# A change to a kernel

A Trainium2 kernel in Tile for eight cores. Each change is traced through the code before it is run; then its result is given, and at the end why.

## The inputs

From the reference program:

~~~python
kernel_name = 'mk_seq_postln_d1_jaxref_r8_9094c1'
~~~

The reference program's inputs, by name, type and shape, before any split over the cores:

~~~text
L0_attn_x: bfloat16 [2, 512, 512]
L0_attn_in_proj_w: bfloat16 [18560, 512]
L0_attn_conv_w: bfloat16 [10240, 1, 4]
L0_attn_conv_b: bfloat16 [10240]
L0_attn_dt_bias: bfloat16 [128]
L0_attn_A_log: bfloat16 [128]
L0_attn_D: bfloat16 [128]
L0_attn_norm_w: bfloat16 [8192]
L0_attn_out_proj_w: bfloat16 [512, 8192]
L0_ffn_lora_A: bfloat16 [8, 16, 512]
L0_ffn_lora_B: bfloat16 [8, 512, 16]
L0_ffn_W: bfloat16 [512, 512]
L0_ffn_bias: bfloat16 [512]
L0_ffn_lora_weights: bfloat16 [8]
~~~

## The kernel

This version passes the check below. Lines that stand in the diff are not repeated here, as marked.

~~~python
import numpy as np
import concourse.bass as bass
import concourse.tile as tile
from concourse import mybir
BF = mybir.dt.bfloat16
F32 = mybir.dt.float32
ALU = mybir.AluOpType
ACT = mybir.ActivationFunctionType
GROUPS = [list(range(8))]
SH = ("core_a", "core_b", "hbm")
# ... lines 11 to 17 stand in the diff
        "L0_attn_A_log": (SH,),
        "L0_attn_D": (SH,),
        "L0_attn_norm_w": (SH,),
        "L0_attn_out_proj_w": (None, SH),
    }
# ... lines 23 to 30 stand in the diff
    isl = t < 3
    iss = (t >= 3) & (t < 6)
    isn = t >= 6
    m = np.zeros((128, 16), np.float32)
    m[:, 0] = -np.isin(t, [1, 2, 4, 5, 7]).astype(np.float32)
    m[:, 1] = -np.isin(t, [2, 5]).astype(np.float32)
    for jj in range(4):
        m[:, 2 + jj] = isl * (j == jj)
# ... lines 39 to 45 stand in the diff
    sp = np.arange(32)
    ml = np.where(((kk[:, None] < 31) & (kk[:, None] < sp[None, :])) | (kk[:, None] == 31), -1e30, 0.0).astype(np.float32)
# ... lines 48 to 54 stand in the diff
    x = ins["L0_attn_x"]
# ... lines 56 to 63 stand in the diff
        wk = es.enter_context(tc.sbuf_pool(name="work", bufs=2))
        ps = es.enter_context(tc.psum_pool(name="ps", bufs=8))
# ... lines 66 to 107 stand in the diff
            for g in range(2):
                nc.gpsimd.dma_start(
# ... lines 110 to 165 stand in the diff
            )
            na = wk.tile([128, 4, 16], F32, name="na", bufs=1)
            nc.vector.scalar_tensor_tensor(out=na[:], in0=r[:], scalar=-1.0, in1=r[:], op0=ALU.mult, op1=ALU.min)
            nc.scalar.activation(na[:], na[:], ACT.Exp)
            nc.scalar.activation(na[:], na[:], ACT.Ln, bias=1.0)
            dt = cp.tile([128, 4, 16], F32, name=f"dt{b}")
            nc.vector.scalar_tensor_tensor(out=dt[:], in0=r[:], scalar=0.0, in1=na[:], op0=ALU.max, op1=ALU.add)
            nc.vector.tensor_scalar(out=dt[:], in0=dt[:], scalar1=100.0, scalar2=0.0, op0=ALU.min, op1=ALU.max)
            ln = wk.tile([128, 4, 16], F32, name="ln", bufs=1)
            nc.vector.tensor_scalar(out=ln[:], in0=dt[:], scalar1=1e-18, scalar2=None, op0=ALU.max)
            nc.scalar.activation(ln[:], ln[:], ACT.Ln)
            dtA = wk.tile([128, 4, 16], F32, name="dtA", bufs=1)
# ... lines 178 to 219 stand in the diff
                nc.vector.tensor_scalar(
# ... lines 221 to 229 stand in the diff
            bks = [bank() for _ in range(4)]
            for i in range(4):
                for q in range(4):
                    nc.tensor.matmul(
                        bks[q][32 * i:32 * i + 32, :].rearrange("p (h l) -> p h l", l=128),
                        mskb[32 * q:32 * q + 32, 0:32],
                        mskb[32 * q:32 * q + 32, 128 - 32 * i:256 - 32 * i].unsqueeze(1).to_broadcast([32, 4, 128]),
                        start=True, stop=False, tile_position=(32 * q, 32 * i), skip_group_check=True,
                    )
            for q in range(4):
                rr = slice(32 * q, 32 * q + 32)
                nc.tensor.matmul(bks[q][:], s["s1"][rr, 128 * z:128 * z + 128], s["mv"][rr, z].rearrange("p j l -> p (j l)"), start=False, stop=True, tile_position=(32 * q, 0), skip_group_check=True)
# ... lines 242 to 249 stand in the diff
            p_ = bank()
            for kt in range(4):
                nc.tensor.matmul(p_[:], lhs(kt), xT[:, kt, 512 * b:512 * b + 512], start=kt == 0, stop=kt == 3)
            k = slot[0] % NP
# ... lines 254 to 265 stand in the diff
            for k in range(4):
                for i in range(4):
                    for j in range(4):
                        nc.tensor.matmul(
                            os_[i][32 * j:32 * j + 32, :],
                            dgw[32 * i:32 * i + 32, 16 * g + 4 * j + k, :],
                            preR[32 * i:32 * i + 32, pres[(b, g, j)], 1 + k:513 + k],
                            start=k == 0, stop=k == 3, tile_position=(32 * i, 32 * j),
                        )
            for i in range(4):
                blk = 4 * g + i
                nc.scalar.activation(xcm[:, blk, bs:bs + 512], os_[i][:], ACT.Silu, bias=smf[:, CB + blk:CB + blk + 1])
                nc.sync.dma_start_transpose(out=xtm[:, b, :, 128 * blk:128 * blk + 128], in_=xcm[:, blk, bs:bs + 512])
        def scale_D(b):
            for blk in range(8):
                sl = xcm[:, blk, 512 * b:512 * b + 512]
                nc.vector.tensor_scalar(out=sl, in0=sl, scalar1=smf[:, DD + blk:DD + blk + 1], scalar2=None, op0=ALU.mult)
        def conv_bc(b):
            bs = 512 * b
            for q, dst in enumerate((bcm, ccm)):
                o_ = bank()
                for k in range(4):
                    nc.tensor.matmul(o_[:], dgb[:, 4 * q + k, :], preR[:, pres[(b, "bc", q)], 1 + k:513 + k], start=k == 0, stop=k == 3)
                nc.scalar.activation(dst[:, bs:bs + 512], o_[:], ACT.Silu, bias=smf[:, CBB + q:CBB + q + 1])
            nc.sync.dma_start_transpose(out=btm[:, b], in_=bcm[:, bs:bs + 512])
        def gate(b, blks):
            bs = 512 * b
            for blk in blks:
                p_ = bank()
                for kt in range(4):
# ... lines 296 to 307 stand in the diff
            e = s["E"][z]
            pS = bank()
            nc.tensor.matmul(pS[:, 0:128], bcm[:, c0:c0 + 128], ccm[:, c0:c0 + 128], start=True, stop=True)
            S = wk.tile([128, 128], BF, name="S")
            nc.scalar.copy(S[:], pS[:, 0:128])
# ... lines 313 to 337 stand in the diff
                o_ = nprev[:, 512 * hf:512 * hf + 512]
# ... lines 339 to 351 stand in the diff
                    blk = 4 * hf + pr
                    for t in range(2):
                        h = 2 * blk + t
                        nc.tensor.matmul(
                            pY[64 * t:64 * t + 64, 128 * pr:128 * pr + 128], xtm[:, b, z, 64 * h:64 * h + 64], M[:, h, :],
                            start=True, stop=z == 0, tile_position=(0, 64 * t),
                        )
                    if z > 0:
                        for t in range(2):
                            h = 2 * blk + t
                            nc.tensor.matmul(
# ... lines 363 to 395 stand in the diff
            mvr = wk.tile([P, 2], F32, name="mvr")
# ... lines 397 to 441 stand in the diff
            for o in range(4):
# ... lines 443 to 544 stand in the diff
~~~

## The check

Each version is built for the chip and then run in the instruction-level simulator with its race detector on. The run must end, and the outputs must be finite and agree with the reference within bounds. A version can fail by a data race, a semaphore race, a deadlock, NaN or inf, wrong values, a read of memory that it has not written, or a refusal by the build. The simulator fills memory that was never written with NaN and refuses most reads of bytes that still belong to an earlier tile. Tile gives a tile its slot at its first write; tiles of one tag take their slots in the order in which the code first writes them, while other ready work may be reordered; a deadlock over slots is found when the kernel is built. The race detector takes semaphore waits and drains, with what follows from them, as order. Queue order serves between TensorE's matmuls and transposes, except in the row-tile case below; on another engine it does not order a compute instruction's write after an earlier compute instruction's read, whatever the distance. It also counts as data races, when nothing orders them, two engines on one PSUM bank and 32-partition quadrant, reads included; two matmuls from different row tiles of one tiling mode into one bank and quadrant; and two Pool instructions in which different Q7 cores both read or both write the same 16 partitions, the cores being counted from each operand's start partition. A wait on an engine's compute instruction covers its earlier compute instructions. Most reads of SBUF or PSUM bytes last written under another tensor's name are refused, padding included.

## Change 1, to the kernel above

~~~diff
--- before.py
+++ after.py
@@ -11,7 +11,9 @@
 NH = 16
 CH = 1024
 NE = 8
-NP = 13
+K1 = 8
+K2 = 10
+NP = 14
 def input_shard_spec():
     return {
         "L0_attn_dt_bias": (SH,),
@@ -23,8 +25,6 @@
 def _consts():
     k = np.arange(128)
     tri = (k[:, None] <= k[None, :]).astype(np.float32)
-    strict = (k[:, None] > k[None, :]).astype(np.float32)
-    ones = np.ones((128, 128), np.float32)
     ident = np.eye(128, dtype=np.float32)
     t = (k % 32) // 4
     j = k % 4
@@ -39,7 +39,6 @@
         m[:, 6 + jj] = (~isl) * (j == jj)
     m[:, 10] = -1.0 * iss + 1.0 * isn
     m[:, 11] = 1.0 * isl
-    m[:, 12] = 1.0 * isn
     i32 = np.zeros((128, 32), np.float32)
     i32[k, k % 32] = 1.0
     kk = k % 32
@@ -48,7 +47,9 @@
     mr = np.zeros((128, 224), np.float32)
     mr[:, 0:96] = (kk == 31)[:, None]
     mr[:, 96:128] = (kk[:, None] == sp[None, :]) & (kk < 31)[:, None]
-    return np.concatenate([tri, strict, ones, ident, i32, m, ml, mr], axis=1)
+    f = np.concatenate([tri, ident, m], axis=1)
+    b = np.concatenate([ident, i32, ml, mr], axis=1).astype(mybir.dt.np(BF))
+    return f, b
 def kernel(tc, ins, outs):
     nc = tc.nc
     out = outs[0]
@@ -56,8 +57,9 @@
     w_in = ins["L0_attn_in_proj_w"]
     conv_w = ins["L0_attn_conv_w"]
     conv_b = ins["L0_attn_conv_b"]
-    cdram = nc.inline_tensor(_consts(), name="ssd_consts")
-    NCST = 128 * 4 + 32 + 16 + 256
+    cf, cb = _consts()
+    cdram = nc.inline_tensor(cf, name="ssd_consts")
+    bdram = nc.inline_tensor(cb, name="ssd_consts_b")
     from contextlib import ExitStack
     with ExitStack() as es:
         cp = es.enter_context(tc.sbuf_pool(name="persist", bufs=1))
@@ -66,42 +68,52 @@
         dr = es.enter_context(tc.tile_pool(name="dram", bufs=1, space=bass.MemoryType.DRAM))
         def bank(dt=F32, cols=512, p=128):
             return ps.tile([p, cols], dt, name="bk", tag="bk")
-        pid = nc.partition_id()
-        cst = cp.tile([128, NCST], F32, name="cst")
-        nc.scalar.dma_start(out=cst[:], in_=cdram[:, :])
-        tri = cst[:, 0:128]
-        strict = cst[:, 128:256]
-        ones = cst[:, 256:384]
-        ident = cst[:, 384:512]
-        i32f = cst[:, 512:544]
-        msk = cst[:, 544:560]
+        def k1(shape, dt, name):
+            return wk.tile(shape, dt, name=name, tag="k1", bufs=K1)
+        def k2(shape, dt, name):
+            return wk.tile(shape, dt, name=name, tag="k2", bufs=K2)
+        es.enter_context(
+            tc.manual_schedule(
+                engines={mybir.EngineType.PE, mybir.EngineType.Activation, mybir.EngineType.DVE, mybir.EngineType.Pool}
+            )
+        )
         xT = cp.tile([128, 4, 1024], BF, name="xT")
         xf = x[:, :, :].flatten_outer_dims()
+        def tload(o, i, eng=None):
+            (eng or nc.sync).dma_start_transpose(out=o, in_=i)
+        tload(xT[:, :, 0:512], xf[0:512, :])
+        pid = nc.partition_id()
         wdtT = cp.tile([128, 4, 16], BF, name="wdtT")
         whP = cp.tile([128, 4, 2, 4, 4, 32], BF, name="whP")
         wgT = cp.tile([128, 4, 1024], BF, name="wgT")
         wbT = cp.tile([128, 4, 128], BF, name="wbT")
         wcT = cp.tile([128, 4, 128], BF, name="wcT")
         wfT = cp.tile([128, 4, 512], BF, name="wfT")
-        def tload(o, i):
-            nc.sync.dma_start_transpose(out=o, in_=i)
         whT = cp.tile([128, 4, 1024], BF, name="whT", tag="wT")
-        def whload(c):
-            tload(whT[:, :, 256 * c:256 * c + 256], w_in[bass.ds(pid * 1024 + (8192 + 256 * c), 256), :])
-        def whperm(g):
-            for kt in range(4):
-                nc.vector.tensor_copy(whP[:, kt, g], whT[:, kt, 512 * g:512 * g + 512].rearrange("p (i j r) -> p j i r", i=4, j=4))
-        tload(xT[:, :, 0:512], xf[0:512, :])
+        cst = cp.tile([128, 272], F32, name="cst")
+        cstb = cp.tile([128, 416], BF, name="cstb")
+        for c in range(4):
+            tload(whT[:, :, 256 * c:256 * c + 256], w_in[bass.ds(pid * 1024 + (8192 + 256 * c), 256), :], nc.scalar)
         tload(wdtT[:], w_in[bass.ds(pid * 16 + 18432, 16), :])
-        whload(0)
-        whload(1)
+        nc.sync.dma_start(out=cst[:], in_=cdram[:, :])
+        nc.sync.dma_start(out=cstb[:], in_=bdram[:, :])
         tload(xT[:, :, 512:1024], xf[512:1024, :])
-        whload(2)
-        whload(3)
         tload(wbT[:], w_in[bass.ds(pid * 128 + 16384, 128), :])
         tload(wcT[:], w_in[bass.ds(pid * 128 + 17408, 128), :])
         for c in range(4):
             tload(wgT[:, :, 256 * c:256 * c + 256], w_in[bass.ds(pid * 1024 + (256 * c), 256), :])
+        tri = cst[:, 0:128]
+        ident = cst[:, 128:256]
+        msk = cst[:, 256:272]
+        identb = cstb[:, 0:128]
+        i32b = cstb[:, 128:160]
+        mskb = cstb[:, 160:416]
+        def whperm(g):
+            for kt in range(4):
+                nc.vector.tensor_copy(whP[:, kt, g], whT[:, kt, 512 * g:512 * g + 512].rearrange("p (i j r) -> p j i r", i=4, j=4))
+        hb = cp.tile([128, 32], BF, name="hb")
+        nc.gpsimd.dma_start(out=hb[:, 0:16], in_=ins["L0_attn_dt_bias"][:].partition_broadcast(128))
+        nc.gpsimd.dma_start(out=hb[:, 16:32], in_=ins["L0_attn_A_log"][:].partition_broadcast(128))
         sm = cp.tile([128, 66], BF, name="sm")
         CB, DD, NW, WP, CBB, WB = 0, 8, 16, 24, 56, 58
         for i in range(4):
@@ -110,56 +122,60 @@
                     out=sm[32 * i:32 * i + 32, WP + 16 * g:WP + 16 * g + 16].rearrange("r (j k) -> r j k", k=4),
                     in_=conv_w[bass.ds(pid * 1024 + (512 * g + 128 * i), 128), 0, :].rearrange("(j r) k -> r j k", r=32),
                 )
-        nc.scalar.dma_start(out=sm[:, CB:CB + 8], in_=conv_b[bass.ds(pid * 1024, 1024)].rearrange("(b p) -> p b", p=128), allow_slow_non_contiguous=True)
+        for q, base in enumerate((8192, 9216)):
+            nc.gpsimd.dma_start(out=sm[:, CBB + q:CBB + q + 1], in_=conv_b[bass.ds(pid * 128 + base, 128)].unsqueeze(1), allow_slow_non_contiguous=True)
+            nc.gpsimd.dma_start(out=sm[:, WB + 4 * q:WB + 4 * q + 4], in_=conv_w[bass.ds(pid * 128 + base, 128), 0, :])
+        nc.gpsimd.dma_start(out=sm[:, CB:CB + 8], in_=conv_b[bass.ds(pid * 1024, 1024)].rearrange("(b p) -> p b", p=128), allow_slow_non_contiguous=True)
         for h in range(2):
-            nc.scalar.dma_start(
+            nc.gpsimd.dma_start(
                 out=sm[64 * h:64 * h + 64, DD:DD + 8],
                 in_=ins["L0_attn_D"][:].rearrange("(b t) -> t b", t=2)[h, :].partition_broadcast(64),
                 allow_slow_non_contiguous=True,
             )
-        nc.scalar.dma_start(out=sm[:, NW:NW + 8], in_=ins["L0_attn_norm_w"][:].rearrange("(b p) -> p b", p=128), allow_slow_non_contiguous=True)
-        for q, base in enumerate((8192, 9216)):
-            nc.scalar.dma_start(out=sm[:, CBB + q:CBB + q + 1], in_=conv_b[bass.ds(pid * 128 + base, 128)].unsqueeze(1), allow_slow_non_contiguous=True)
-            nc.scalar.dma_start(out=sm[:, WB + 4 * q:WB + 4 * q + 4], in_=conv_w[bass.ds(pid * 128 + base, 128), 0, :])
-        smf = cp.tile([128, 66], F32, name="smf")
-        nc.vector.tensor_copy(smf[:], sm[:])
-        hb = cp.tile([128, 32], BF, name="hb")
-        nc.gpsimd.dma_start(out=hb[:, 0:16], in_=ins["L0_attn_dt_bias"][:].partition_broadcast(128))
-        nc.gpsimd.dma_start(out=hb[:, 16:32], in_=ins["L0_attn_A_log"][:].partition_broadcast(128))
+        nc.gpsimd.dma_start(out=sm[:, NW:NW + 8], in_=ins["L0_attn_norm_w"][:].rearrange("(b p) -> p b", p=128), allow_slow_non_contiguous=True)
+        preR = cp.tile([128, NP, 516], BF, name="preR")
+        nc.vector.memset(preR[:, :, 0:4], 0.0)
+        onesb = cp.tile([128, 128], BF, name="onesb")
+        nc.vector.memset(onesb[:], 1.0)
+        onesf = cp.tile([128, 128], F32, name="onesf")
+        nc.vector.memset(onesf[:], 1.0)
+        strict = cp.tile([128, 128], F32, name="strict")
         expA = cp.tile([128, 16], F32, name="expA")
         nc.scalar.preload_act_table_set("natural_log_exp_and_others")
         nc.scalar.activation(expA[:], hb[:, 16:32], ACT.Exp)
-        identb = cp.tile([128, 128], BF, name="identb")
-        nc.vector.tensor_copy(identb[:], ident)
-        i32b = cp.tile([128, 32], BF, name="i32b")
-        nc.vector.tensor_copy(i32b[:], i32f)
-        mskb = cp.tile([128, 256], BF, name="mskb")
-        nc.vector.tensor_copy(mskb[:], cst[:, 560:816])
+        smf = cp.tile([128, 66], F32, name="smf")
         dgw = cp.tile([128, 32, 32], BF, name="dgw")
-        nc.vector.tensor_tensor(
-            out=dgw[:],
-            in0=i32b[:].unsqueeze(1).to_broadcast([128, 32, 32]),
-            in1=sm[:, WP:WP + 32].unsqueeze(2).to_broadcast([128, 32, 32]),
-            op=ALU.mult,
-        )
         dgb = cp.tile([128, 8, 128], BF, name="dgb")
-        for q in range(8):
-            nc.vector.tensor_scalar(out=dgb[:, q, :], in0=identb[:], scalar1=smf[:, WB + q:WB + q + 1], scalar2=None, op0=ALU.mult)
+        def conv_consts():
+            nc.vector.tensor_copy(smf[:], sm[:])
+            nc.vector.tensor_tensor(
+                out=dgw[:],
+                in0=i32b.unsqueeze(1).to_broadcast([128, 32, 32]),
+                in1=sm[:, WP:WP + 32].unsqueeze(2).to_broadcast([128, 32, 32]),
+                op=ALU.mult,
+            )
+            for q in range(8):
+                nc.vector.tensor_scalar(out=dgb[:, q, :], in0=identb, scalar1=smf[:, WB + q:WB + q + 1], scalar2=None, op0=ALU.mult)
         xcm = cp.tile([128, 8, 1024], BF, name="xcm")
         xtm = cp.tile([128, 2, 4, 1024], BF, name="xtm")
         sg = cp.tile([128, 8, 1024], BF, name="sg")
         bcm = cp.tile([128, 1024], BF, name="bcm")
         ccm = cp.tile([128, 1024], BF, name="ccm")
         btm = cp.tile([128, 2, 4, 128], BF, name="btm")
-        dram_eA = [dr.tile([4, 16, 128], BF, name=f"eAd{b}") for b in range(2)]
+        dram_eA = [dr.tile([16, 512], BF, name=f"eAd{b}") for b in range(2)]
         st = {}
-        def dt_path(b):
+        def dt_a(b):
+            s = st[b] = dict(E={})
             pd = bank()
             for z in range(4):
                 for kt in range(4):
                     nc.tensor.matmul(
                         pd[:, 16 * z:16 * z + 16], xT[:, kt, 512 * b + 128 * z:512 * b + 128 * z + 128], wdtT[:, kt, :], start=kt == 0, stop=kt == 3
                     )
+            arep = k2([128, 16, 8, 4], F32, "arep")
+            lrep = k2([128, 16, 8, 4], F32, "lrep")
+            nc.vector.memset(arep[:, :, 6:8, :], 0.0)
+            nc.vector.memset(lrep[:, :, 0:6, :], 0.0)
             r = wk.tile([128, 4, 16], F32, name="r", bufs=1)
             nc.vector.tensor_tensor(
                 out=r[:], in0=pd[:, 0:64].rearrange("p (z h) -> p z h", h=16), in1=hb[:, 0:16].unsqueeze(1).to_broadcast([128, 4, 16]), op=ALU.add
@@ -178,42 +194,39 @@
             nc.vector.scalar_tensor_tensor(
                 out=dtA[:], in0=dt[:], scalar=-1.0, in1=expA[:].unsqueeze(1).to_broadcast([128, 4, 16]), op0=ALU.mult, op1=ALU.mult
             )
-            arep = wk.tile([128, 16, 8, 4], F32, name="arep", bufs=1)
-            lrep = wk.tile([128, 16, 8, 4], F32, name="lrep", bufs=1)
-            nc.vector.memset(arep[:, :, 6:8, :], 0.0)
-            nc.gpsimd.memset(lrep[:, :, 0:6, :], 0.0)
             nc.vector.tensor_copy(arep[:, :, 0:6, :], dtA[:].rearrange("p z (q j) -> p (z q) j", j=4).unsqueeze(2).to_broadcast([128, 16, 6, 4]))
             nc.vector.tensor_copy(lrep[:, :, 6:8, :], ln[:].rearrange("p z (q j) -> p (z q) j", j=4).unsqueeze(2).to_broadcast([128, 16, 2, 4]))
+            s.update(dt=dt, dtA=dtA, arep=arep, lrep=lrep)
+        def dt_b1(b):
+            s = st[b]
             pv = bank()
-            af = arep[:].rearrange("p a t j -> p (a t j)")
-            lf = lrep[:].rearrange("p a t j -> p (a t j)")
+            af = s["arep"][:].rearrange("p a t j -> p (a t j)")
+            lf = s["lrep"][:].rearrange("p a t j -> p (a t j)")
             for z in range(4):
                 nc.tensor.matmul(pv[:, 128 * z:128 * z + 128], af[:, 128 * z:128 * z + 128], tri, start=True, stop=False)
                 nc.tensor.matmul(pv[:, 128 * z:128 * z + 128], lf[:, 128 * z:128 * z + 128], ident, start=False, stop=True)
             pw = bank()
-            dtAf = dtA[:].rearrange("p z h -> p (z h)")
-            nc.tensor.matmul(pw[:, 0:64], strict, dtAf, start=True, stop=True)
-            nc.tensor.matmul(pw[:, 64:128], ones, dtAf, start=True, stop=True)
+            dtAf = s["dtA"][:].rearrange("p z h -> p (z h)")
+            nc.tensor.matmul(pw[:, 0:64], strict[:], dtAf, start=True, stop=True)
+            nc.tensor.matmul(pw[:, 64:128], onesf[:], dtAf, start=True, stop=True)
+            ear = k1([128, 512], BF, "ear")
+            nc.scalar.activation(ear[:], pv[:], ACT.Exp)
+            nc.sync.dma_start(
+                out=dram_eA[b][:, :].rearrange("(q h) l -> q h l", h=4), in_=ear[:].rearrange("(q t) l -> q t l", t=32)[:, 0:4, :]
+            )
             ew = wk.tile([128, 128], F32, name="ew", bufs=1)
             nc.scalar.activation(ew[:], pw[:, 0:128], ACT.Exp)
-            w = cp.tile([128, 4, 16], BF, name=f"w{b}")
-            nc.vector.tensor_tensor(out=w[:], in0=ew[:, 0:64].rearrange("p (z h) -> p z h", h=16), in1=dt[:], op=ALU.mult)
-            dcy = cp.tile([128, 4, 16], F32, name=f"dcy{b}")
-            nc.vector.tensor_copy(dcy[:], ew[:, 64:128].rearrange("p (z h) -> p z h", h=16))
-            ear = wk.tile([128, 512], BF, name="ear", bufs=1)
-            nc.scalar.activation(ear[:], pv[:], ACT.Exp)
-            for q in range(4):
-                nc.scalar.dma_start(
-                    out=dram_eA[b][:, 4 * q:4 * q + 4, :].rearrange("z h l -> h z l"),
-                    in_=ear[32 * q:32 * q + 4, :].rearrange("h (z l) -> h z l", l=128),
-                )
-            hi = wk.tile([128, 512], BF, name="hi", bufs=1)
+            s.update(pv=pv, ew=ew)
+        def dt_b2(b):
+            s = st[b]
+            pv, ew = s["pv"], s["ew"]
+            hi = k1([128, 512], BF, "hi")
             nc.vector.tensor_copy(hi[:], pv[:])
-            r1 = wk.tile([128, 512], F32, name="r1", bufs=1)
+            r1 = k2([128, 512], F32, "r1")
             nc.vector.scalar_tensor_tensor(out=r1[:], in0=hi[:], scalar=msk[:, 0:1], in1=pv[:], op0=ALU.mult, op1=ALU.add)
-            mid = wk.tile([128, 512], BF, name="mid", bufs=1)
+            mid = k1([128, 512], BF, "mid")
             nc.vector.tensor_copy(mid[:], r1[:])
-            val = wk.tile([128, 512], BF, name="val", bufs=1)
+            val = k1([128, 512], BF, "val")
             nc.vector.scalar_tensor_tensor(out=val[:], in0=mid[:], scalar=msk[:, 1:2], in1=r1[:], op0=ALU.mult, op1=ALU.add)
             mv = wk.tile([128, 4, 4, 128], BF, name=f"mv{b}", tag="eab")
             for jj in range(4):
@@ -221,9 +234,13 @@
                     out=mv[:, :, jj, :], in0=val[:].rearrange("p (z l) -> p z l", l=128),
                     scalar1=msk[:, 2 + jj:3 + jj], scalar2=msk[:, 6 + jj:7 + jj], op0=ALU.mult, op1=ALU.add,
                 )
-            s1 = cp.tile([128, 512], BF, name=f"s1{b}")
+            s1 = k1([128, 512], BF, "s1")
             nc.vector.tensor_scalar(out=s1[:], in0=val[:], scalar1=msk[:, 10:11], scalar2=msk[:, 11:12], op0=ALU.mult, op1=ALU.add)
-            st[b] = dict(w=w, dcy=dcy, mv=mv, s1=s1, E={})
+            w = cp.tile([128, 4, 16], BF, name=f"w{b}")
+            nc.vector.tensor_tensor(out=w[:], in0=ew[:, 0:64].rearrange("p (z h) -> p z h", h=16), in1=s["dt"][:], op=ALU.mult)
+            dcy = cp.tile([128, 4, 16], F32, name=f"dcy{b}")
+            nc.vector.tensor_copy(dcy[:], ew[:, 64:128].rearrange("p (z h) -> p z h", h=16))
+            s.update(w=w, dcy=dcy, mv=mv, s1=s1)
         def decay(b, z):
             s = st[b]
             e = wk.tile([128, 16, 128], BF, name="e", bufs=NE)
@@ -242,8 +259,6 @@
             for q in range(4):
                 nc.scalar.activation(e[:, 4 * q:4 * q + 4, :], bks[q][:].rearrange("p (h l) -> p h l", l=128), ACT.Exp)
             s["E"][z] = e
-        preR = cp.tile([128, NP, 516], BF, name="preR")
-        nc.gpsimd.memset(preR[:, :, 0:4], 0.0)
         slot = [0]
         pres = {}
         def proj(key, lhs, b):
@@ -254,12 +269,10 @@
             slot[0] += 1
             nc.vector.tensor_copy(preR[:, k, 4:516], p_[:])
             pres[key] = k
-        def proj_x(b, g):
-            for j in range(4):
-                proj((b, g, j), lambda kt: whP[:, kt, g, j].rearrange("p i r -> p (i r)"), b)
-        def proj_bc(b):
-            for q, wt in enumerate((wbT, wcT)):
-                proj((b, "bc", q), lambda kt: wt[:, kt, :], b)
+        def proj_x(b, g, j):
+            proj((b, g, j), lambda kt: whP[:, kt, g, j].rearrange("p i r -> p (i r)"), b)
+        def proj_bc(b, q):
+            proj((b, "bc", q), lambda kt: (wbT, wcT)[q][:, kt, :], b)
         def conv_x(b, g):
             bs = 512 * b
             os_ = [bank() for _ in range(4)]
@@ -296,12 +309,12 @@
                     nc.tensor.matmul(p_[:], wgT[:, kt, 128 * blk:128 * blk + 128], xT[:, kt, bs:bs + 512], start=kt == 0, stop=kt == 3)
                 nc.scalar.activation(sg[:, blk, bs:bs + 512], p_[:], ACT.Silu)
         recvA = cp.tile([64, 512], BF, name="recvA")
-        recvB = cp.tile([48, 512], BF, name="recvB")
-        recvC = cp.tile([16, 512], BF, name="recvC")
+        recvB = cp.tile([32, 512], BF, name="recvB")
+        recvC = cp.tile([32, 512], BF, name="recvC")
         def rslot(b, z):
             if b == 0:
                 return recvA[16 * z:16 * z + 16, :]
-            return recvC[:] if z == 3 else recvB[16 * z:16 * z + 16, :]
+            return (recvC if z >= 2 else recvB)[16 * (z % 2):16 * (z % 2) + 16, :]
         def prep(b, z):
             s = st[b]
             c0 = 512 * b + 128 * z
@@ -313,25 +326,20 @@
             nc.vector.tensor_tensor(out=e[:], in0=e[:], in1=S[:].unsqueeze(1).to_broadcast([128, 16, 128]), op=ALU.mult)
             if z > 0:
                 eab = wk.tile([128, 16, 128], BF, name="eab", tag="eab")
-                nc.sync.dma_start(out=eab[:].rearrange("p h l -> p (h l)"), in_=dram_eA[b][z].rearrange("h l -> (h l)").partition_broadcast(128))
+                nc.sync.dma_start(out=eab[:], in_=dram_eA[b][:, 128 * z:128 * z + 128].partition_broadcast(128))
                 nc.vector.tensor_tensor(out=eab[:], in0=eab[:], in1=ccm[:, c0:c0 + 128].unsqueeze(1).to_broadcast([128, 16, 128]), op=ALU.mult)
                 s["C", z] = eab
-            if z < 3:
-                xs = wk.tile([128, 16, 64], BF, name="xs")
-                nc.gpsimd.tensor_tensor(
-                    out=xs[:], in0=xtm[:, b, z, :].rearrange("p (h c) -> p h c", c=64), in1=s["w"][:, z, :].unsqueeze(2).to_broadcast([128, 16, 64]), op=ALU.mult
-                )
-                s["xs", z] = xs
+        def mkxs(b, z):
+            s = st[b]
+            xs = k2([128, 16, 64], BF, "xs")
+            nc.gpsimd.tensor_tensor(
+                out=xs[:], in0=xtm[:, b, z, :].rearrange("p (h c) -> p h c", c=64), in1=s["w"][:, z, :].unsqueeze(2).to_broadcast([128, 16, 64]), op=ALU.mult
+            )
+            s["xs", z] = xs
         def state(b, z):
             s = st[b]
-            nprev = wk.tile([128, 1024], BF, name="prev")
+            nprev = k2([128, 1024], BF, "prev")
             xs = s["xs", z]
-            if z > 0:
-                prev = s["prev", z]
-                tmp = wk.tile([128, 16, 64], BF, name="ptmp", bufs=1)
-                nc.gpsimd.tensor_tensor(
-                    out=tmp[:], in0=prev[:].rearrange("p (h c) -> p h c", c=64), in1=s["dcy"][:, z, :].unsqueeze(2).to_broadcast([128, 16, 64]), op=ALU.mult
-                )
             for hf in range(2):
                 pst = bank()
                 nc.tensor.matmul(pst[:], btm[:, b, z, :], xs[:, 8 * hf:8 * hf + 8, :].rearrange("p h c -> p (h c)"), start=True, stop=True)
@@ -339,13 +347,19 @@
                 if z == 0:
                     nc.scalar.copy(o_, pst[:])
                 else:
-                    nc.vector.tensor_tensor(out=o_, in0=pst[:], in1=tmp[:, 8 * hf:8 * hf + 8, :].rearrange("p h c -> p (h c)"), op=ALU.add)
+                    nc.vector.tensor_tensor(out=o_, in0=pst[:], in1=s["tmp"][:, 8 * hf:8 * hf + 8, :].rearrange("p h c -> p (h c)"), op=ALU.add)
             s["prev", z + 1] = nprev
+            if z < 2:
+                tmp = k2([128, 16, 64], BF, "ptmp")
+                nc.gpsimd.tensor_tensor(
+                    out=tmp[:], in0=nprev[:].rearrange("p (h c) -> p h c", c=64), in1=s["dcy"][:, z + 1, :].unsqueeze(2).to_broadcast([128, 16, 64]), op=ALU.mult
+                )
+                s["tmp"] = tmp
         def yg(b, z):
             s = st[b]
             c0 = 512 * b + 128 * z
             M = s["E"][z]
-            g = wk.tile([128, 8, 128], BF, name="g")
+            g = k2([128, 8, 128], BF, "g")
             for hf in range(2):
                 pY = bank()
                 for pr in range(4):
@@ -363,33 +377,40 @@
                                 pY[64 * t:64 * t + 64, 128 * pr:128 * pr + 128], s["prev", z][:, 64 * h:64 * h + 64], s["C", z][:, h, :],
                                 start=False, stop=True, tile_position=(0, 64 * t),
                             )
-                y = wk.tile([128, 4, 128], BF, name="y")
+                y = k1([128, 4, 128], BF, "y")
                 nc.vector.tensor_tensor(out=y[:], in0=pY[:].rearrange("p (a l) -> p a l", l=128), in1=xcm[:, 4 * hf:4 * hf + 4, c0:c0 + 128], op=ALU.add)
                 nc.vector.tensor_tensor(out=g[:, 4 * hf:4 * hf + 4, :], in0=y[:], in1=sg[:, 4 * hf:4 * hf + 4, c0:c0 + 128], op=ALU.mult)
-            g2 = wk.tile([128, 8, 128], BF, name="g2", bufs=1)
-            nc.scalar.activation(g2[:], g[:], ACT.Square)
-            s["g", z] = (g, g2)
+            s["g", z] = g
+        def sq(b, z):
+            g2 = k2([128, 8, 128], BF, "g2")
+            nc.scalar.activation(g2[:], st[b]["g", z][:], ACT.Square)
+            st[b]["g2", z] = g2
         def outp(b, z):
-            g, g2 = st[b]["g", z]
+            g, g2 = st[b]["g", z], st[b]["g2", z]
+            po = bank()
+            for blk in range(4):
+                nc.tensor.matmul(po[:], g[:, blk, :], woT[:, blk, :], start=blk == 0, stop=False)
             pq = bank()
             for blk in range(8):
                 nc.tensor.matmul(pq[:, 0:1], g2[:, blk, :], onesb[:, 0:1], start=blk == 0, stop=blk == 7)
+            for blk in range(4, 8):
+                nc.tensor.matmul(po[:], g[:, blk, :], woT[:, blk, :], start=False, stop=blk == 7)
             rs = wk.tile([128, 1], F32, name="rs")
             nc.vector.tensor_scalar(out=rs[:], in0=pq[:, 0:1], scalar1=1.0 / 1024.0, scalar2=1e-5, op0=ALU.mult, op1=ALU.add)
-            nc.gpsimd.tensor_tensor(out=rs[:], in0=rs[:], in1=mhalf[:], op=ALU.pow)
-            po = bank()
-            for blk in range(8):
-                nc.tensor.matmul(po[:], g[:, blk, :], woT[:, blk, :], start=blk == 0, stop=blk == 7)
-            part = wk.tile([128, 512], BF, name="part", bufs=4)
+            nc.scalar.activation(rs[:], rs[:], ACT.Ln)
+            nc.scalar.activation(rs[:], rs[:], ACT.Exp, scale=-0.5)
+            part = wk.tile([128, 512], BF, name="part", bufs=6)
             nc.scalar.activation(part[:], po[:], ACT.Copy, scale=rs[:, 0:1])
             st[b]["part", z] = part
-        def reduce(b, z):
-            part = st[b]["part", z]
-            ro = rslot(b, z)
-            with tc.collective(replica_groups=GROUPS, shared_outs=[ro], shared_ins=[part[:]], sems=1) as cc:
+        def reduce(*bz):
+            ros = [rslot(*k) for k in bz]
+            parts = [st[b]["part", z] for b, z in bz]
+            with tc.collective(replica_groups=GROUPS, shared_outs=ros, shared_ins=[p[:] for p in parts], sems=1) as cc:
                 (sem,) = cc.sems
-                inc = cc.remote_dma_broadcast_einops(ro, part[:], remote_sem=sem, reduce="R (S p) n -> S p n", op=ALU.add)
-                cc.wait_inc(sem, inc, acquire=[ro], acquire_for_writing=[part[:]])
+                inc = 0
+                for ro, part in zip(ros, parts):
+                    inc += cc.remote_dma_broadcast_einops(ro, part[:], remote_sem=sem, reduce="R (S p) n -> S p n", op=ALU.add)
+                cc.wait_inc(sem, inc, acquire=ros, acquire_for_writing=[p[:] for p in parts])
         def layernorm(src, dst, P):
             bst = wk.tile([P, 6], F32, name="bst")
             nc.vector.bn_stats(bst[:], src)
@@ -397,45 +418,46 @@
             nc.vector.bn_aggr(mvr[:], bst[:])
             rstd = wk.tile([P, 1], F32, name="rstd")
             nc.vector.tensor_scalar(out=rstd[:], in0=mvr[:, 1:2], scalar1=1e-5, scalar2=None, op0=ALU.add)
-            nc.gpsimd.tensor_tensor(out=rstd[:], in0=rstd[:], in1=mhalf[0:P, :], op=ALU.pow)
+            nc.scalar.activation(rstd[:], rstd[:], ACT.Ln)
+            nc.scalar.activation(rstd[:], rstd[:], ACT.Exp, scale=-0.5)
             nc.vector.tensor_scalar(out=dst, in0=src, scalar1=mvr[:, 0:1], scalar2=rstd[:, 0:1], op0=ALU.subtract, op1=ALU.mult)
-        PARTS = [(recvA, 64, 0, 0), (recvB, 48, 1, 0), (recvC, 16, 1, 3)]
+        PARTS = [(recvA, 64, 0, 0), (recvB, 32, 1, 0), (recvC, 32, 1, 2)]
         every = [dr.tile([8, P, 512], BF, name=f"every{i}") for i, (_, P, _, _) in enumerate(PARTS)]
         xres = []
         def final(i):
             rc, P, b, z0 = PARTS[i]
-            v = wk.tile([P, 512], F32, name="v", bufs=1)
+            v = k2([P, 512], F32, "v")
             nc.vector.tensor_tensor(out=v[:], in0=rc[:], in1=xres[i][:], op=ALU.add)
-            x1 = wk.tile([P, 512], BF, name="x1", bufs=1)
+            x1 = k1([P, 512], BF, "x1")
             layernorm(v[:], x1[:], P)
             pt = bank(BF, 512)
             for kt in range(4):
                 nc.tensor.transpose(pt[:, P * kt:P * kt + P], x1[:, 128 * kt:128 * kt + 128], identb[0:P, 0:P])
-            x1T = wk.tile([128, 4 * P], BF, name="x1T", bufs=1)
+            x1T = k1([128, 4 * P], BF, "x1T")
             nc.vector.tensor_copy(x1T[:], pt[:, 0:4 * P])
             pf = bank()
             nc.tensor.matmul(pf[0:P, :], onesb[0:1, 0:P], biasr[0:1, :], start=True, stop=False)
             for kt in range(4):
                 nc.tensor.matmul(pf[0:P, :], x1T[:, P * kt:P * kt + P], wfT[:, kt, :], start=False, stop=kt == 3)
-            v2 = wk.tile([P, 512], F32, name="v", bufs=1)
+            v2 = k2([P, 512], F32, "v2")
             nc.vector.tensor_tensor(out=v2[:], in0=pf[0:P, :], in1=x1[:], op=ALU.add)
-            y = wk.tile([P, 512], BF, name="yo", bufs=1)
+            y = k1([P, 512], BF, "yo")
             layernorm(v2[:], y[:], P)
             with tc.collective(replica_groups=GROUPS, shared_outs=[every[i][:]], sems=1) as cc:
                 (sem,) = cc.sems
                 inc = cc.remote_dma_broadcast_einops(every[i][:], y[:], remote_sem=sem, repeat="R p f -> S R p f")
                 cc.wait_inc(sem, inc, acquire=[every[i][:]])
-            for z in range(P // 16):
-                nc.sync.dma_start(
-                    out=out[b, 128 * (z0 + z):128 * (z0 + z) + 128, :].rearrange("(r p) f -> r p f", p=16), in_=every[i][:, 16 * z:16 * z + 16, :]
-                )
+            nc.sync.dma_start(
+                out=out[b, 128 * z0:128 * z0 + 8 * P, :].rearrange("(z r p) f -> r z (p f)", p=16, r=8),
+                in_=every[i][:, :, :].rearrange("r (z p) f -> r z (p f)", p=16),
+            )
         def late_loads():
             for i, (_, P, b, z0) in enumerate(PARTS):
                 t_ = cp.tile([P, 512], BF, name=f"xres{i}")
                 for z in range(P // 16):
                     nc.gpsimd.dma_start(out=t_[16 * z:16 * z + 16, :], in_=xf[bass.ds(pid * 16 + (512 * b + 128 * (z0 + z)), 16), :])
                 xres.append(t_)
-        def ffn_weights():
+        def ffn_loads():
             loA = cp.tile([128, 512], BF, name="loA")
             nc.gpsimd.dma_start(out=loA[:], in_=ins["L0_ffn_lora_A"][:, :, :].flatten_outer_dims())
             loB = cp.tile([128, 4, 8, 16], BF, name="loB")
@@ -443,102 +465,143 @@
                 nc.gpsimd.dma_start(out=loB[:, o], in_=ins["L0_ffn_lora_B"][:, 128 * o:128 * o + 128, :].rearrange("n o r -> o n r"))
             lwb = cp.tile([128, 8], BF, name="lwb")
             nc.gpsimd.dma_start(out=lwb[:], in_=ins["L0_ffn_lora_weights"][:].partition_broadcast(128))
-            loBc = wk.tile([128, 4, 8, 16], BF, name="loBc", bufs=1)
+            biasr = cp.tile([1, 512], BF, name="biasr")
+            nc.gpsimd.dma_start(out=biasr[:], in_=ins["L0_ffn_bias"][:].unsqueeze(0))
+            return loA, loB, lwb, biasr
+        def ffn_weights():
+            loBc = k1([128, 4, 8, 16], BF, "loBc")
             for o in range(4):
                 nc.vector.scalar_tensor_tensor(
                     out=loBc[:, o], in0=loB[:, o], scalar=2.0, in1=lwb[:].unsqueeze(2).to_broadcast([128, 8, 16]), op0=ALU.mult, op1=ALU.mult
                 )
             plo = bank(BF, 512)
             for o in range(4):
-                nc.tensor.transpose(plo[:, 128 * o:128 * o + 128], loBc[:, o].rearrange("p n r -> p (n r)"), identb[:])
-            loBT = wk.tile([128, 512], BF, name="loBT", bufs=1)
+                nc.tensor.transpose(plo[:, 128 * o:128 * o + 128], loBc[:, o].rearrange("p n r -> p (n r)"), identb)
+            loBT = k1([128, 512], BF, "loBT")
             nc.vector.tensor_copy(loBT[:], plo[:])
             for kt in range(4):
                 pwf = bank()
                 nc.tensor.matmul(pwf[:], loA[:, 128 * kt:128 * kt + 128], loBT[:], start=True, stop=True)
                 nc.vector.tensor_tensor(out=wfT[:, kt, :], in0=pwf[:], in1=wfT[:, kt, :], op=ALU.add)
-        onesb = cp.tile([128, 128], BF, name="onesb")
-        nc.vector.memset(onesb[:], 1.0)
-        mhalf = cp.tile([128, 1], F32, name="mhalf")
-        nc.vector.memset(mhalf[:], -0.5)
-        with tc.manual_schedule(engines={mybir.EngineType.Activation}):
-            dt_path(0)
-            whperm(0)
-            proj_x(0, 0)
-            dt_path(1)
-            whperm(1)
-            woT = cp.tile([128, 8, 512], BF, name="woT", tag="wT")
-            tload(woT[:], ins["L0_attn_out_proj_w"][:, :])
-            tload(wfT[:], ins["L0_ffn_W"][:, :])
-            proj_x(0, 1)
-            for z in range(4):
-                decay(0, z)
-            proj_bc(0)
-            for z in range(NE - 4):
-                decay(1, z)
-            nc.scalar.preload_act_table_set("silu_and_others")
-            conv_x(0, 0)
-            proj_x(1, 0)
-            conv_x(0, 1)
-            proj_x(1, 1)
-            conv_bc(0)
-            proj_bc(1)
-            scale_D(0)
-            gate(0, range(8))
-            conv_x(1, 0)
-            conv_x(1, 1)
-            conv_bc(1)
-            scale_D(1)
+        def gates(b, *blks):
+            gate(b, blks)
+        whperm(0)
+        dt_a(0)
+        nc.vector.tensor_scalar(out=strict[:], in0=tri, scalar1=-1.0, scalar2=1.0, op0=ALU.mult, op1=ALU.add)
+        proj_x(0, 0, 0)
+        proj_x(0, 0, 1)
+        dt_b1(0)
+        whperm(1)
+        woT = cp.tile([128, 8, 512], BF, name="woT", tag="wT")
+        tload(woT[:], ins["L0_attn_out_proj_w"][:, :])
+        tload(wfT[:], ins["L0_ffn_W"][:, :])
+        proj_x(0, 0, 2)
+        dt_b2(0)
+        proj_x(0, 0, 3)
+        dt_a(1)
+        decay(0, 0)
+        proj_x(0, 1, 0)
+        dt_b1(1)
+        proj_x(0, 1, 1)
+        decay(0, 1)
+        proj_x(0, 1, 2)
+        dt_b2(1)
+        proj_x(0, 1, 3)
+        decay(0, 2)
+        proj_bc(0, 0)
+        conv_consts()
+        proj_bc(0, 1)
+        decay(0, 3)
         late_loads()
-        biasr = cp.tile([1, 512], BF, name="biasr")
-        nc.gpsimd.dma_start(out=biasr[:], in_=ins["L0_ffn_bias"][:].unsqueeze(0))
+        loA, loB, lwb, biasr = ffn_loads()
+        proj_x(1, 0, 0)
+        decay(1, 0)
+        proj_x(1, 0, 1)
+        decay(1, 1)
+        proj_x(1, 0, 2)
+        decay(1, 2)
+        proj_x(1, 0, 3)
+        decay(1, 3)
+        nc.scalar.preload_act_table_set("silu_and_others")
+        conv_x(0, 0)
+        proj_x(1, 1, 0)
+        proj_x(1, 1, 1)
+        conv_x(0, 1)
+        proj_x(1, 1, 2)
+        proj_x(1, 1, 3)
+        conv_bc(0)
+        proj_bc(1, 0)
+        proj_bc(1, 1)
         for blk in range(8):
             nc.vector.tensor_scalar(out=woT[:, blk, :], in0=woT[:, blk, :], scalar1=smf[:, NW + blk:NW + blk + 1], scalar2=None, op0=ALU.mult)
+        gates(0, 0, 1)
+        conv_x(1, 0)
+        gates(0, 2, 3)
+        conv_x(1, 1)
+        ffn_weights()
+        gates(0, 4, 5)
+        conv_bc(1)
+        scale_D(0)
+        gates(0, 6, 7)
+        mkxs(0, 0)
+        mkxs(0, 1)
+        prep(0, 0)
+        gates(1, 0)
+        prep(0, 1)
+        gates(1, 1)
+        yg(0, 0)
+        state(0, 0)
+        scale_D(1)
         for rc, P, _, _ in PARTS:
             nc.gpsimd.tensor_copy(rc[:, 0:8], xtm[0:P, 1, 3, :].rearrange("p (k c) -> p k c", c=128)[:, :, 0])
             nc.gpsimd.tensor_copy(rc[:, 8:9], btm[0:P, 1, 3, 0:1])
-        prep(0, 0)
-        prep(0, 1)
-        yg(0, 0)
-        state(0, 0)
-        gate(1, range(0, 3))
+        gates(1, 2)
         prep(0, 2)
+        mkxs(0, 2)
+        gates(1, 3, 4)
         yg(0, 1)
         state(0, 1)
-        outp(0, 0)
-        gate(1, range(3, 6))
+        gates(1, 5)
         prep(0, 3)
+        gates(1, 6)
         yg(0, 2)
         state(0, 2)
+        mkxs(1, 0)
+        gates(1, 7)
+        nc.scalar.preload_act_table_set("natural_log_exp_and_others")
+        sq(0, 0)
+        prep(1, 0)
+        outp(0, 0)
+        sq(0, 1)
+        yg(0, 3)
+        mkxs(1, 1)
+        prep(1, 1)
         outp(0, 1)
-        reduce(0, 0)
-        gate(1, range(6, 8))
-        prep(1, 0)
-        yg(0, 3)
-        outp(0, 2)
-        reduce(0, 1)
-        prep(1, 1)
+        sq(0, 2)
         yg(1, 0)
         state(1, 0)
-        outp(0, 3)
-        reduce(0, 2)
-        ffn_weights()
+        mkxs(1, 2)
+        outp(0, 2)
+        sq(0, 3)
         prep(1, 2)
         yg(1, 1)
         state(1, 1)
-        outp(1, 0)
-        reduce(0, 3)
+        outp(0, 3)
+        sq(1, 0)
+        reduce((0, 0), (0, 1), (0, 2), (0, 3))
         prep(1, 3)
         yg(1, 2)
         state(1, 2)
+        outp(1, 0)
+        sq(1, 1)
+        yg(1, 3)
         outp(1, 1)
-        reduce(1, 0)
-        yg(1, 3)
+        sq(1, 2)
+        final(0)
         outp(1, 2)
-        reduce(1, 1)
-        final(0)
+        sq(1, 3)
+        reduce((1, 0), (1, 1))
         outp(1, 3)
-        reduce(1, 2)
-        reduce(1, 3)
+        reduce((1, 2), (1, 3))
         final(1)
         final(2)
~~~

### Trace

1. The hunks, in order.
 - Constants: NP 13 to 14, plus K1=8 and K2=10.
 - `_consts` returns an F32 array and a BF array, loaded as `cst` and `cstb`.
 - Tags `k1` and `k2` are added, and the manual schedule covers PE, Activation, DVE and Pool.
 - Loads are reordered, with `whT` transposes on the Activation queue and the `sm` loads on Pool.
 - `strict`, `onesf` and `onesb` are built on chip, and `conv_consts` is deferred.
 - `dt_path` splits into `dt_a`, `dt_b1` and `dt_b2`. `dram_eA` becomes [16, 512], written by one DMA.
 - `recvB` and `recvC` become 32 rows each.
 - `mkxs`, `sq` and `ptmp` move. `pow` becomes Ln then Exp.
 - `part` gets 6 buffers, and `reduce` takes several chunks.
 - The final store becomes one DMA, and the main sequence is rewritten.

2. Constant shapes. `f` has 128+128+16 = 272 columns, matching `cst`. `b` has 128+32+32+224 = 416, matching `cstb`, and `mskb = cstb[:, 160:416]` has 256. Mask column 12 has no printed reader. `strict` is 1 - tri, so k<=j becomes k>j. It is written on DVE after `dt_a(0)`, before the PE reads it in `dt_b1(0)`.

3. Writers of `sm`. Columns 0-7, 8-15, 16-23, 24-55, 56-57 and 58-65 each have a Pool-queue DMA. `conv_consts` copies all 66 into `smf` before `conv_x(0, 0)`, whose bias reads `smf`. All are written under their own name.

4. SBUF space.
 - Persist: xT, whP, wgT and wT are 32768, wfT 4096, wb and wc 2048, preR 14448. xcm, xtm and sg are 49152, bcm, ccm and btm 6144, dgw and dgb 4096. recv and xres are 6144, loA, loB and biasr 3072, small tiles about 5150. Sum: about 127100.
 - Work: e 32768, eab 8192, k1 8192, k2 20480, part 6144, others about 2300. Sum: about 78100.
 - Together about 205200 of about 212800 bytes. It fits.

5. `preR` slots. x(0,0) takes 0-3, x(0,1) 4-7, bc(0) 8-9, x(1,0) 10-13. x(1,1,0) and x(1,1,1) then take 0 and 1, after `conv_x(0, 0)` has read them. (1,1,2) and (1,1,3) take 2 and 3. bc(1) takes 4 and 5 after `conv_x(0, 1)`. No live slot is overwritten, and the lead columns stay zero from the memset.

6. Could `k1` lock? ear, hi, mid, val and s1 of b=0 take five. Only s1 must last until `decay(0, 3)`, and the next five fit beside it. The y tiles come later and die within `yg`. `final` needs few. No cycle.

7. Could `k2` lock under fixed order? Tile picks slots from those free. At `sq(0, 0)` the live tiles are g00, g01, g02, prev3 and xs10, plus the new g2: six. After `mkxs(1, 2)` live are g02, g2_02, g03, xs11, g10, prev, tmp and xs12: eight. In `state(1, 1)` the peak is about eight: g03, g2_03, g10, g11, xs11, xs12, the new prev and the old tmp. xs11 and the old tmp then die before the new tmp is written. Ten slots suffice.

8. Tag `eab`. mv0, mv1, eab(0,1), (0,2), (0,3), (1,1), (1,2), (1,3) with two slots. eab(0,3) comes after `yg(0, 1)`, eab(1,2) after `yg(0, 3)`, eab(1,3) after `yg(1, 1)`. mv0 is last read in `decay(0, 3)`, mv1 in `decay(1, 3)`, both earlier. The eight `e` tiles fit NE=8.

9. Single-buffer tiles. dtA(0) is read in `dt_b1(0)` before `dt_a(1)`. ew(0) is read in `dt_b2(0)` before `dt_b1(1)`. woT's first write follows `whperm(1)`, the last read of whT. Order holds each time.

10. PSUM. Eight banks: pv stays live from `dt_b1` to `dt_b2` with only projection banks, pd and pw beside it. `decay` wants four. In `outp`, po and pq are different banks, so pq's start does not clear po's bits between blocks 3 and 4. In `conv_x` each bank sees one row tile. No conflict appears.

11. The state chain. `state(0, 0)` writes tmp from nprev and dcy column 1. `state(0, 1)` adds it and makes the one with column 2, and `state(0, 2)` adds that. This equals the old product. `mkxs` precedes every `state`.

12. Gates and scaling. sg b=0 blocks 0-7 precede `yg(0, 0)`, and b=1 blocks precede `yg(1, 0)`. `scale_D(0)` writes xcm after its transposes are traced, and Tile orders that write behind them.

13. Ln and Exp. `rs` is a mean square plus 1e-5, always positive, and exp(-0.5 ln v) is the old power. The table reload follows the last Silu in `gates(1, 7)`. Accuracy is ample for BF outputs.

14. Reduction. Four parts stay live until `reduce((0, 0), ...)`. parts (1,0) and (1,1) make at most six, and (1,2) comes after that reduce. The wait uses the summed `inc` on one semaphore, so it needs every broadcast. `rslot(1, 2)` gives recvC rows 0-15 and z=3 rows 16-31, and PARTS has z0=2 with 32 rows. All agree.

15. Transposes on two queues. Two streams in flight corrupt data according to the Trainium skill on DMA, but Tile serializes them. In the order written, the Activation queue's transposes wait only for xT's load, which waits on nothing there. No loop. The `rc` copies still read xtm(1,3) and btm, tying the collectives to the last transposes.

16. The ear DMA: `in_=ear[:].rearrange("(q t) l -> q t l", t=32)[:, 0:4, :]`. Its dim 0 steps 32 partitions and its second dim steps one whole partition. Values meant are rows 32q+h, sent to DRAM row 4q+h, and the readback `[:, 128 * z:...]` gives heads by l, as intended. But the Trainium skill on DMA warns that a non-leading dim stepping partitions on the SBUF side builds and runs on the chip yet mis-addresses. By that rule h=1 would read beyond ear's row, in other k1 bytes. The old loop had the partition in dim 0. No printed line shows whether the simulator follows the flat pattern or the chip's addressing. This stays open.

17. The final store is DRAM to DRAM. Output row 128z+16r+p pairs with `every[r, 16z+p]`, and sizes match at 8P rows.

18. Weighing. Slots, banks, space, ordering and arithmetic close. The riskiest access is the ear DMA of step 16. No printed line closes it, since it turns on how the SBUF pattern is walked. If walked as the chip does, the first fault is a read of unwritten or foreign bytes. If walked flat, values are right. As the warning says that such a pattern builds and runs, the forecast leans to a pass, with that read as the main danger.

Verdict before the run: it passes the check (chance of passing: 62 in 100).

### Result

The version read memory that it had not written, or went out of bounds.

~~~text
concourse.bass_interp.WorkerFailure: Worker process crashed during simulation: 1 (exit code 1), 2 (exit code 1), 3 (exit code 1), 4 (exit code 1), 5 (exit code 1), 6 (exit code 1), 7 (exit code 1), 8 (exit code 1)
Worker 1 raised ValueError: ear_252: access pattern [[16384, 4], [1, 2048]] at element offset 0, with 2-byte elements, spans bytes [0, 4096) of each partition, counted from the tensor's first byte there, but the tensor's bytes there are [0, 1024). On trn2 a run past the end does not wrap into the next partition: it lands on whatever is allocated after the tensor in the same one. Keep the access inside the tensor, or allocate one tensor that covers the whole range
(The other workers' errors are in this exception's `raised`, and on stderr.)
~~~

## Trying a fix

Step 16 found it: the ear store. Its h and l dims merge into the message's [1, 2048], 4 x 512 elements or 4096 bytes, beyond ear's 1024-byte row; 16384 is 32 x 512 and steps partitions. Four stores with the partition in dim 0 cure it.

~~~diff
--- before.py
+++ after.py
@@ -212,7 +212,6 @@
             ear = k1([128, 512], BF, "ear")
             nc.scalar.activation(ear[:], pv[:], ACT.Exp)
-            nc.sync.dma_start(
-                out=dram_eA[b][:, :].rearrange("(q h) l -> q h l", h=4), in_=ear[:].rearrange("(q t) l -> q t l", t=32)[:, 0:4, :]
-            )
+            for q in range(4):
+                nc.sync.dma_start(out=dram_eA[b][4 * q:4 * q + 4, :], in_=ear[32 * q:32 * q + 4, :])
             ew = wk.tile([128, 128], F32, name="ew", bufs=1)
             nc.scalar.activation(ew[:], pw[:, 0:128], ACT.Exp)
~~~

Each store now reads four adjacent partitions, 512 elements each, inside ear, and fills rows 4q to 4q+3, so all 16 rows are written and the readback in prep keeps its layout. No tile or byte is added; ear merely has four readers. The crash came early enough to hide later faults in the new collectives, the Ln and Exp arithmetic or a race, which is the remaining risk. Chance of passing: 79 in 100.

The patched version passed the check.

The run confirms that the four stores cure the fault and that the rest of change 1 then passes with them; the patched version was not run on a chip. What is given up is the single store of `ear` per `b`; its move to the sync queue and the [16, 512] layout stay. The later faults that the forecast feared did not show.

## Why change 1 failed

The deciding rule stands in the message and in the Trainium skill's pages on SBUF and DMA: the partition comes from dim 0 alone, and later dims run along that same partition.

The kernel before the change had four stores, each with `in_=ear[32 * q:32 * q + 4, :]`, which kept the four partitions in dim 0 and split only the columns further.

A chip would be harmed: the DMA page reports, as measured on trn2, that such an access builds, runs and takes the bytes of whatever is allocated next, so wrong factors would reach `dram_eA`.

The trace in hindsight. Step 16 found the exact place and the rule, then left open whether the checker walks the pattern flat, and step 18 leaned to a pass because such a pattern "builds and runs". The risk could be weighed the other way beforehand: the row is 512 elements and the merged run 2048, and the stated check refuses most reads of bytes that were never written or were last written under another tensor's name. A pattern that the skill says mis-addresses is a fault, not a tie.

Step 10 says that pv has "only projection banks, pd and pw beside it". That is false for b=1: `decay(0, 1)`, with its four banks, stands between `dt_b1(1)` and `dt_b2(1)`. Those four and pv make five of the eight banks, so the step's conclusion is not upset, and the patched version passed.

To carry over. When several DMAs from SBUF are folded into one by a rearranged view, check that only dim 0 steps partitions, and compare the run of the later dims with the tensor's bytes per partition.
